# Cross-attention pipeline: PV matmuls and output scaling deferred by one slot, value rounding and transposing rescheduled, and two PSUM banks for the last units' probability transposes

A Trainium2 kernel in raw Bass, reviewed for correctness before it was run.

## The reference

~~~python
import numpy as np
import jax
import jax.numpy as jnp
def _softmax(x, axis=-1):
    return jax.nn.softmax(x, axis=axis)
def _gelu(x):
    return jax.nn.gelu(x, approximate=True)
def _silu(x):
    return jax.nn.silu(x)
def _sigmoid(x):
    return jax.nn.sigmoid(x)
def _layernorm(x, axis=-1, eps=1e-05):
    m = jnp.mean(x, axis=axis, keepdims=True)
    v = jnp.var(x, axis=axis, keepdims=True)
    return (x - m) / jnp.sqrt(v + eps)
def _scatter_add(tgt, idx, src, axis=0):
    return tgt.at[idx].add(src)
def _segment_sum(src, seg, n):
    return jax.ops.segment_sum(src, seg, n)
kernel_name = 'mk_perceiver_d1_seqx_r4_82c844'
def setup_inputs(seed: int=0):
    np.random.seed(seed)
    _w = jnp.asarray
    def _rec_inputs():
        import jax
        import jax.numpy as jnp
        _rk = jax.random.key(seed)
        x = 7.22e-05 + 1 * jax.random.normal(jax.random.fold_in(_rk, 1), (1, 256, 512), jnp.float32)
        _lenS = 256 - jax.random.randint(jax.random.fold_in(_rk, 7), (1,), 0, max(1, 256 // 4) + 1, jnp.int32)
        _lenS2 = 4096 - jax.random.randint(jax.random.fold_in(_rk, 8), (1,), 0, max(1, 4096 // 4) + 1, jnp.int32)
        _ctx_2048P = jax.random.normal(jax.random.fold_in(_rk, 11), (1, 16, 512), jnp.float32)
        _ctx_2048c = jax.random.dirichlet(jax.random.fold_in(_rk, 511), 0.3 * jnp.ones((16,), jnp.float32), (1, 4096))
        _ctx_2048t = jnp.einsum('bsk,bkd->bsd', _ctx_2048c, _ctx_2048P)
        _ctx_2048t = _ctx_2048t * jax.lax.rsqrt(jnp.mean(jnp.square(_ctx_2048t)) + 1e-12) * 0.953939
        ctx_2048 = -0.000514642 + 1.00011 * (_ctx_2048t + 0.3 * jax.random.normal(jax.random.fold_in(_rk, 611), (1, 4096, 512), jnp.float32))
        return (x, ctx_2048)
    x, ctx_2048 = _rec_inputs()
    def _L0_xattn_setup():
        import jax, jax.numpy as jnp
        import numpy as np
        D_MODEL = 512
        NUM_HEADS = 16
        HEAD_DIM = D_MODEL // NUM_HEADS
        def _fq_sym(x, axis):
            s = jnp.max(jnp.abs(x), axis=axis, keepdims=True) / 127.0
            s = jnp.maximum(s, 1e-08)
            q = jnp.clip(jnp.round(x / s), -127.0, 127.0) * s
            return x + jax.lax.stop_gradient(q - x)
        def _fq_unsigned(x, axis):
            s = jnp.max(x, axis=axis, keepdims=True) / 255.0
            s = jnp.maximum(s, 1e-08)
            q = jnp.clip(jnp.round(x / s), 0.0, 255.0) * s
            return x + jax.lax.stop_gradient(q - x)
        key = jax.random.key(seed)
        ks = jax.random.split(key, 8)
        B, N, M, C = (2, 512, 128, D_MODEL)
        return {'x': jax.random.normal(ks[0], (B, N, C), jnp.float32), 'cond': jax.random.normal(ks[1], (B, M, C), jnp.float32), 'Wq': jax.random.normal(ks[2], (C, C), jnp.float32) * 0.02, 'bq': jnp.zeros((C,), jnp.float32), 'Wkv': jax.random.normal(ks[3], (C, 2 * C), jnp.float32) * 0.02, 'bkv': jnp.zeros((2 * C,), jnp.float32), 'Wp': jax.random.normal(ks[4], (C, C), jnp.float32) * 0.02, 'bp': jnp.zeros((C,), jnp.float32)}
    _L0_xattn_all = _L0_xattn_setup()
    _L0_xattn_in = {k: v for k, v in _L0_xattn_all.items() if k in ('Wq', 'bq', 'Wkv', 'bkv', 'Wp', 'bp')}
    del _L0_xattn_all
    def _L0_attn_setup():
        import jax, jax.numpy as jnp
        import numpy as np
        D, NH, DH, DC, DCQ, DHR = (512, 16, 128, 128, 384, 64)
        B, L = (2, 512)
        ROPE_THETA = 10000.0
        def _rope(x):
            dim = x.shape[-1]
            seq = x.shape[1]
            inv_freq = 1.0 / ROPE_THETA ** (jnp.arange(0, dim, 2, dtype=jnp.float32) / dim)
            ang = jnp.arange(seq, dtype=jnp.float32)[:, None] * inv_freq[None, :]
            cos = jnp.concatenate([jnp.cos(ang), jnp.cos(ang)], -1)[None, :, None, :]
            sin = jnp.concatenate([jnp.sin(ang), jnp.sin(ang)], -1)[None, :, None, :]
            x1, x2 = (x[..., :dim // 2], x[..., dim // 2:])
            rot = jnp.concatenate([-x2, x1], -1)
            return x * cos + rot * sin
        key = jax.random.key(seed)
        ks = jax.random.split(key, 9)
        w = lambda k, shp: jax.random.normal(k, shp, jnp.float32) * 0.02
        return dict(x=jax.random.normal(ks[0], (B, L, D), jnp.float32), W_D_Q=w(ks[1], (D, DCQ)), W_U_Q=w(ks[2], (DCQ, NH * DH)), W_Q_R=w(ks[3], (DCQ, NH * DHR)), W_D_KV=w(ks[4], (D, DC)), W_U_K=w(ks[5], (DC, NH * DH)), W_K_R=w(ks[6], (D, NH * DHR)), W_U_V=w(ks[7], (DC, NH * DH)), W_O=w(ks[8], (NH * DH, D)))
    _L0_attn_all = _L0_attn_setup()
    _L0_attn_in = {k: v for k, v in _L0_attn_all.items() if k in ('W_D_Q', 'W_U_Q', 'W_Q_R', 'W_D_KV', 'W_U_K', 'W_K_R', 'W_U_V', 'W_O')}
    del _L0_attn_all
    def _L0_ffn_setup():
        import jax, jax.numpy as jnp
        import numpy as np
        ACT_BITS = 8
        EPS = 1e-05
        def act_quant(x, bits=ACT_BITS):
            qb = float(2 ** (bits - 1))
            scale = qb / jnp.clip(jnp.max(jnp.abs(x), axis=-1, keepdims=True), EPS)
            xq = jnp.clip(jnp.round(x * scale), -qb, qb - 1) / scale
            return x + jax.lax.stop_gradient(xq - x)
        def weight_quant(w):
            scale = 1.0 / jnp.clip(jnp.mean(jnp.abs(w)), EPS)
            wq = jnp.clip(jnp.round(w * scale), -1.0, 1.0) / scale
            return w + jax.lax.stop_gradient(wq - w)
        def fwht(x):
            shape = x.shape
            n = shape[-1]
            x = x.reshape(-1, n)
            h = 1
            while h < n:
                x = x.reshape(-1, n // (2 * h), 2, h)
                a, b = (x[..., 0, :], x[..., 1, :])
                x = jnp.stack([a + b, a - b], axis=-2).reshape(-1, n)
                h *= 2
            return (x * (1.0 / np.sqrt(n)).astype(np.float32)).reshape(shape)
        def bitlinear(x, w):
            return jnp.einsum('bsh,oh->bso', act_quant(x), weight_quant(w))
        def h_bitlinear(x, w):
            return jnp.einsum('bsh,oh->bso', act_quant(fwht(x)), weight_quant(w))
        key = jax.random.key(seed)
        k1, k2, k3, k4 = jax.random.split(key, 4)
        H, I = (512, 2048)
        B, S = (4, 512)
        std_in = 1.0 / np.sqrt(H)
        std_mid = 1.0 / np.sqrt(I)
        return {'x': jax.random.normal(k1, (B, S, H), dtype=jnp.float32), 'w_gate': jax.random.normal(k2, (I, H), dtype=jnp.float32) * std_in, 'w_up': jax.random.normal(k3, (I, H), dtype=jnp.float32) * std_in, 'w_down': jax.random.normal(k4, (H, I), dtype=jnp.float32) * std_mid}
    _L0_ffn_all = _L0_ffn_setup()
    _L0_ffn_in = {k: v for k, v in _L0_ffn_all.items() if k in ('w_gate', 'w_up', 'w_down')}
    del _L0_ffn_all
    return {'x': x, 'ctx_2048': ctx_2048, 'L0_xattn_Wq': _L0_xattn_in['Wq'], 'L0_xattn_bq': _L0_xattn_in['bq'], 'L0_xattn_Wkv': _L0_xattn_in['Wkv'], 'L0_xattn_bkv': _L0_xattn_in['bkv'], 'L0_xattn_Wp': _L0_xattn_in['Wp'], 'L0_xattn_bp': _L0_xattn_in['bp'], 'L0_attn_W_D_Q': _L0_attn_in['W_D_Q'], 'L0_attn_W_U_Q': _L0_attn_in['W_U_Q'], 'L0_attn_W_Q_R': _L0_attn_in['W_Q_R'], 'L0_attn_W_D_KV': _L0_attn_in['W_D_KV'], 'L0_attn_W_U_K': _L0_attn_in['W_U_K'], 'L0_attn_W_K_R': _L0_attn_in['W_K_R'], 'L0_attn_W_U_V': _L0_attn_in['W_U_V'], 'L0_attn_W_O': _L0_attn_in['W_O'], 'L0_ffn_w_gate': _L0_ffn_in['w_gate'], 'L0_ffn_w_up': _L0_ffn_in['w_up'], 'L0_ffn_w_down': _L0_ffn_in['w_down']}
def reference(x, ctx_2048, L0_xattn_Wq, L0_xattn_bq, L0_xattn_Wkv, L0_xattn_bkv, L0_xattn_Wp, L0_xattn_bp, L0_attn_W_D_Q, L0_attn_W_U_Q, L0_attn_W_Q_R, L0_attn_W_D_KV, L0_attn_W_U_K, L0_attn_W_K_R, L0_attn_W_U_V, L0_attn_W_O, L0_ffn_w_gate, L0_ffn_w_up, L0_ffn_w_down):
    import jax
    import jax.numpy as jnp
    def _L0_xattn_ref(x, cond, Wq, bq, Wkv, bkv, Wp, bp):
        import jax, jax.numpy as jnp
        import numpy as np
        D_MODEL = 512
        NUM_HEADS = 16
        HEAD_DIM = D_MODEL // NUM_HEADS
        def _fq_sym(x, axis):
            s = jnp.max(jnp.abs(x), axis=axis, keepdims=True) / 127.0
            s = jnp.maximum(s, 1e-08)
            q = jnp.clip(jnp.round(x / s), -127.0, 127.0) * s
            return x + jax.lax.stop_gradient(q - x)
        def _fq_unsigned(x, axis):
            s = jnp.max(x, axis=axis, keepdims=True) / 255.0
            s = jnp.maximum(s, 1e-08)
            q = jnp.clip(jnp.round(x / s), 0.0, 255.0) * s
            return x + jax.lax.stop_gradient(q - x)
        B, N, C = x.shape
        H, hd = (NUM_HEADS, HEAD_DIM)
        q = (x @ Wq + bq).reshape(1, B * N, H, hd)
        kv = (cond @ Wkv + bkv).reshape(1, -1, 2, H, hd)
        k, v = (kv[:, :, 0], kv[:, :, 1])
        scale = 1.0 / np.sqrt(hd).astype(np.float32)
        q = jnp.transpose(q * scale, (0, 2, 1, 3))
        k = jnp.transpose(k, (0, 2, 1, 3))
        v = jnp.transpose(v, (0, 2, 1, 3))
        q = _fq_sym(q, axis=-1)
        k = _fq_sym(k, axis=-1)
        v = _fq_sym(v, axis=2)
        attn = jnp.einsum('bhqd,bhkd->bhqk', q, k)
        attn = jax.nn.softmax(attn.astype(jnp.float32), axis=-1)
        attn = _fq_unsigned(attn, axis=-1)
        out = jnp.einsum('bhqk,bhkd->bhqd', attn, v)
        out = jnp.transpose(out, (0, 2, 1, 3)).reshape(B, N, C)
        return out @ Wp + bp
    def _L0_attn_ref(x, W_D_Q, W_U_Q, W_Q_R, W_D_KV, W_U_K, W_K_R, W_U_V, W_O):
        import jax, jax.numpy as jnp
        import numpy as np
        D, NH, DH, DC, DCQ, DHR = (512, 16, 128, 128, 384, 64)
        B, L = (2, 512)
        ROPE_THETA = 10000.0
        def _rope(x):
            dim = x.shape[-1]
            seq = x.shape[1]
            inv_freq = 1.0 / ROPE_THETA ** (jnp.arange(0, dim, 2, dtype=jnp.float32) / dim)
            ang = jnp.arange(seq, dtype=jnp.float32)[:, None] * inv_freq[None, :]
            cos = jnp.concatenate([jnp.cos(ang), jnp.cos(ang)], -1)[None, :, None, :]
            sin = jnp.concatenate([jnp.sin(ang), jnp.sin(ang)], -1)[None, :, None, :]
            x1, x2 = (x[..., :dim // 2], x[..., dim // 2:])
            rot = jnp.concatenate([-x2, x1], -1)
            return x * cos + rot * sin
        Bq, Lq, _ = x.shape
        qc = x @ W_D_Q
        q_base = (qc @ W_U_Q).reshape(Bq, Lq, NH, DH)
        q_rope = (qc @ W_Q_R).reshape(Bq, Lq, NH, DHR)
        c = x @ W_D_KV
        k_base = (c @ W_U_K).reshape(Bq, Lq, NH, DH)
        k_rope = (x @ W_K_R).reshape(Bq, Lq, NH, DHR)
        v = (c @ W_U_V).reshape(Bq, Lq, NH, DH)
        q_rope = _rope(q_rope)
        k_rope = _rope(k_rope)
        q = jnp.concatenate([q_base, q_rope], -1)
        k = jnp.concatenate([k_base, k_rope], -1)
        scale = DH ** (-0.5)
        scores = jnp.einsum('bqhd,bkhd->bhqk', q, k) * scale
        attn = jax.nn.softmax(scores, axis=-1)
        out = jnp.einsum('bhqk,bkhd->bqhd', attn, v).reshape(Bq, Lq, NH * DH)
        return out @ W_O
    def _L0_ffn_ref(x, w_gate, w_up, w_down):
        import jax, jax.numpy as jnp
        import numpy as np
        ACT_BITS = 8
        EPS = 1e-05
        def act_quant(x, bits=ACT_BITS):
            qb = float(2 ** (bits - 1))
            scale = qb / jnp.clip(jnp.max(jnp.abs(x), axis=-1, keepdims=True), EPS)
            xq = jnp.clip(jnp.round(x * scale), -qb, qb - 1) / scale
            return x + jax.lax.stop_gradient(xq - x)
        def weight_quant(w):
            scale = 1.0 / jnp.clip(jnp.mean(jnp.abs(w)), EPS)
            wq = jnp.clip(jnp.round(w * scale), -1.0, 1.0) / scale
            return w + jax.lax.stop_gradient(wq - w)
        def fwht(x):
            shape = x.shape
            n = shape[-1]
            x = x.reshape(-1, n)
            h = 1
            while h < n:
                x = x.reshape(-1, n // (2 * h), 2, h)
                a, b = (x[..., 0, :], x[..., 1, :])
                x = jnp.stack([a + b, a - b], axis=-2).reshape(-1, n)
                h *= 2
            return (x * (1.0 / np.sqrt(n)).astype(np.float32)).reshape(shape)
        def bitlinear(x, w):
            return jnp.einsum('bsh,oh->bso', act_quant(x), weight_quant(w))
        def h_bitlinear(x, w):
            return jnp.einsum('bsh,oh->bso', act_quant(fwht(x)), weight_quant(w))
        gate = bitlinear(x, w_gate)
        up = bitlinear(x, w_up)
        intermediate = jax.nn.silu(gate) * up
        return h_bitlinear(intermediate, w_down)
    x = x + _L0_xattn_ref(_layernorm(x, axis=-1), ctx_2048, L0_xattn_Wq, L0_xattn_bq, L0_xattn_Wkv, L0_xattn_bkv, L0_xattn_Wp, L0_xattn_bp)
    x = x + _L0_attn_ref(_layernorm(x, axis=-1), L0_attn_W_D_Q, L0_attn_W_U_Q, L0_attn_W_Q_R, L0_attn_W_D_KV, L0_attn_W_U_K, L0_attn_W_K_R, L0_attn_W_U_V, L0_attn_W_O)
    x = x + _L0_ffn_ref(_layernorm(x, axis=-1), L0_ffn_w_gate, L0_ffn_w_up, L0_ffn_w_down)
    return x
_drawn_inputs = setup_inputs
def setup_inputs(seed=0):
    import zlib
    import numpy as np
    out = dict(_drawn_inputs(seed))
    spreads = {'L0_xattn_bq': (0.0, 0.8), 'L0_xattn_bkv': (0.0, 0.1), 'L0_xattn_bp': (0.0, 0.1)}
    factors = {'L0_xattn_Wq': 7.542,
     'L0_attn_W_D_Q': 8.0,
     'L0_attn_W_U_Q': 8.0,
     'L0_attn_W_Q_R': 8.0,
     'L0_attn_W_D_KV': 3.481,
     'L0_attn_W_U_K': 8.0,
     'L0_attn_W_K_R': 8.0,
     'L0_attn_W_U_V': 3.523,
     'L0_attn_W_O': 3.539}
    for name, (base, spread) in spreads.items():
        noise = np.random.default_rng([zlib.crc32(name.encode()), seed]).standard_normal(out[name].shape)
        drawn = base * np.exp(spread * noise) if base else spread * noise
        out[name] = jnp.asarray(drawn.astype(out[name].dtype))
    for name, factor in factors.items():
        out[name] = (out[name] * factor).astype(out[name].dtype)
    return out
~~~

## The kernel before

This version passed the check below.

Parts that the change does not touch are left out, as marked.

~~~python
from contextlib import ExitStack
import math
import numpy as np
import concourse.bass as bass
from concourse import mybir
F32 = mybir.dt.float32
BF16 = mybir.dt.bfloat16
I32 = mybir.dt.int32
ALU = mybir.AluOpType
ACT = mybir.ActivationFunctionType
AX = mybir.AxisListType.X
P = 128
D = 512
N = 256
QT = N // P
M = 4096
KC = D // P
H, HD = 16, 32
G = 4
HG = H // G
TOK = 512
STEPS = M // TOK
SLOTS = 2 * HG
UNITS = H * QT
SCW = 1024
NCH = M // SCW
MAGIC = 12582912.0
EPS = 1e-5
LN255 = math.log(255.0)
BY_DVE = (0,)
NH, DH, DR = 16, 128, 64
DCQ, DCV = 384, 128
QC = DCQ // P
I = 2048
IB = I // P
def build(nc, x, ctxT, wkv, bkvT, wq, bq, wp, bp, wdq, wuq, wqr, wdkv, wuk, wkr, wuv, wo,
          wg, wu, wd, ident, identb, rotate, cosT, sinT, had, out):
    with ExitStack() as es:
        sk_dram = nc.dram_tensor("key_scales", [G, P, P], F32).ap()
        ARENA = 208896 // 4
        arena = es.enter_context(nc.sbuf_tensor("arena", [P, ARENA], F32))
# ... lines 42 to 71 left out
        def small(shape, dt=F32, name=[0]):
            name[0] += 1
            return es.enter_context(nc.sbuf_tensor(f"small{name[0]}", [P] + shape, dt))
# ... lines 75 to 110 left out
        vinv = small([G])
        smax = small([2, NCH])
        mfin = small([2])
        ebias = small([2])
        rsum = small([UNITS, 2])
        rtot = small([UNITS])
        rinv = small([UNITS])
        ps = es.enter_context(nc.psum_tensor("ps", [P, 8, 512], F32))
        def sem(name):
            return es.enter_context(nc.semaphore(name))
        ld_ctx = [sem(f"ld_ctx{j}") for j in range(STEPS)]
        ld_wkv = [sem("ld_wk"), sem("ld_wv")]
        ld_x, ld_wq, ld_const, ld_bq = sem("ld_x"), sem("ld_wq"), sem("ld_const"), sem("ld_bq")
        ld_skb = [sem(f"ld_skb{b}") for b in range(3)]
        st_sk = sem("st_sk")
        chain = sem("dve_chain")
        achain = sem("act_chain")
        s_std, s_xn, s_xnT, s_xnTe, s_q, s_qb, s_qT, s_qTe = (sem(n) for n in (
            "std_done", "xn_done", "xnT_psum", "xnT_sbuf", "q_psum", "qb_done", "qT_psum", "qT_sbuf"))
        s_var = sem("var_done")
        kmax, kscale, kinvs = sem("k_max"), sem("k_scale"), sem("k_inverse")
        kproj, kevac, kx, kxu, kbr, kbt, kbe = (sem(n) for n in (
            "k_projected", "k_evacuated", "k_turned", "k_scaled", "k_rounded", "k_back", "k_stored"))
        vscale, vunit, kunit = sem("v_scales"), sem("v_units"), sem("k_units")
        vproj, vevac, vabs, vint, vtr, vst = (sem(n) for n in (
            "v_projected", "v_evacuated", "v_absmax", "v_rounded", "v_turned", "v_stored"))
        skt, sktE = sem("sk_turned"), sem("sk_evacuated")
        scs, scu, mf, eb, ex, pr = (sem(n) for n in (
            "scores_psum", "scores_scaled", "max_done", "exp_bias", "exp_done", "p_rounded"))
        rt = sem("sum_done")
        tp, tdve, tact, pv, pvu = (sem(n) for n in (
            "p_turned", "pT_by_dve", "pT_by_act", "pv_psum", "pv_used"))
        off = o_ctx
        mla = {}
        for name, shape in (("dq", [KC, DCQ]), ("dkv", [KC, DCV]), ("kr", [KC, NH * DR]), ("qr", [QC, NH * DR]),
                            ("uk", [NH * DH]), ("uq", [QC, NH * DH]), ("uv", [NH * DH])):
            mla[name] = at(off, shape)
            off += 4 * int(np.prod(shape))
        assert off <= o_skb
        WCH = 2048
        wg32 = at(o_ctx + 8192, [KC, I])
        wu32 = at(o_ctx + 8192 + 32768, [KC, I])
# ... lines 153 to 201 left out
        ld_xr, ld_wp, ld_rope = sem("ld_xr"), sem("ld_wp"), sem("ld_rope")
        ld_wo, ld_g, ld_u, ld_d = sem("ld_wo"), sem("ld_gate"), sem("ld_up"), sem("ld_down")
        oxt, oxe, wpp, oxp, x1s = (sem(n) for n in ("ox_turned", "ox_stored", "wp_scaled", "ox_projected", "x1_done"))
        pj, pja, pjd, rp, rpu = (sem(n) for n in ("job_done", "job_by_act", "job_by_dve", "rotated", "rope_done"))
        sc2, nb2, ex2, pn2, pt2, pe2, av2, as2, wo2 = (sem(n) for n in (
            "scores2", "bias2", "exp2", "p2_scaled", "p2_turned", "p2_stored", "av2", "av2_stored", "wo2_done"))
        ones_s, wgs, wum, gq = sem("ones_set"), sem("w_summed"), sem("w_mean"), sem("gate_up_rounded")
        xis, xit, xie, gp, ga, gd = (sem(n) for n in (
            "xi_done", "xi_turned", "xi_stored", "gate_up_psum", "silu_done", "gated"))
        wda, wdm, wdsc, wdr, wdch = sem("down_abs"), sem("down_mean_psum"), sem("down_scale"), sem("down_rounded"), sem("pool_chain")
        fw, ut, ue, hp, ye, tis, tit, tie, dn, fin, st_out = (sem(n) for n in (
            "butterflies", "u_turned", "u_stored", "had_psum", "y_stored", "ti_done", "ti_turned", "ti_stored",
            "down_psum", "x3_done", "st_out"))
        def pairs(dst, w, src, kc, blocks):
            return [(dst[:, b:b + 2, :], [(lambda k, m=m: w(k, m), src, kc) for m in (b, b + 1)])
                    for b in range(0, blocks, 2)]
        def jobs():
# ... lines 219 to 229 left out
            for t in range(QT):
                for c in range(4):
                    out.append((v2[:, t, c * 512:(c + 1) * 512],
                                [(lambda k, t=t: qccT[:, QC, t * P:(t + 1) * P],
                                  lambda k, c=c: mla["uv"][:, c * 512:(c + 1) * 512], 1)]))
            return out
        JOBS = jobs()
        NJ = len(JOBS)
        KR0, QR0, UK0, UQ0, V0 = 2, 6, 10, 18, 26
        NROPE = NH // 2
        need_w = {0: ["dq"], 1: ["dkv"], KR0: ["kr"], QR0: ["qr"], UK0: ["uk"], UQ0: ["uq"], V0: ["uv"]}
        block = es.enter_context(nc.Block())
        SLOT0, SLOT_END = -SLOTS, UNITS + 2
        def tasks(s):
            g = (s + SLOTS) // SLOTS
            i = (s + SLOTS) % SLOTS
            return [(g, 2 * i), (g, 2 * i + 1)] if g < G else []
        def skb_half(h, half):
            return 2 * h + half
        @block.sync
        def _(sp):
            sp.dma_start(x_sb, x.rearrange("(t p) d -> p t d", p=P)).then_inc(ld_x, 16)
            sp.dma_start(id32[:, :], ident).then_inc(ld_const, 16)
            sp.dma_start(idb[:, :], identb).then_inc(ld_const, 16)
            sp.dma_start(bkv_sb[:, :], bkvT).then_inc(ld_const, 16)
# ... lines 255 to 263 left out
            for g in range(G):
# ... lines 265 to 270 left out
                for hh in range(HG):
                    for half in range(2):
                        n = skb_half(HG * g + hh, half)
                        if n >= 3:
                            h3, f3 = (n - 3) // 2, (n - 3) % 2
                            sp.wait_ge(scu, NCH * (2 * h3 + 1) + 2 * f3 + 2)
                        src = sk_dram[g].rearrange("(h t) p -> h (t p)", h=HG)[
                            hh:hh + 1, half * (M // 2):(half + 1) * (M // 2)]
                        sp.dma_start(skb[:, n % 3], src.partition_broadcast(P)).then_inc(ld_skb[n % 3], 16)
                    if hh == 0 and g + 1 < G:
                        sp.wait_ge(vproj, STEPS * (g + 1))
                        sp.dma_start(wkv_sb[:, 1], wkv[:, g + 1, 1]).then_inc(ld_wkv[1], 16)
            sp.wait_ge(vproj, STEPS * G)
            sp.wait_ge(vint, NCH * G)
            for name, src in (("dq", wdq), ("dkv", wdkv), ("kr", wkr), ("qr", wqr), ("uk", wuk), ("uq", wuq), ("uv", wuv)):
                sp.dma_start(mla[name], src).then_inc(ld_a[name], 16)
# ... lines 287 to 289 left out
            sp.dma_start(wo_sb, wo).then_inc(ld_wo, 16)
            sp.dma_start(wu32, wu).then_inc(ld_u, 16)
            sp.wait_ge(sc2, NH)
            sp.dma_start(wd32, wd).then_inc(ld_d, 16)
            for t in range(QT):
                sp.wait_ge(fin, t + 1)
                sp.dma_start(out.rearrange("(t p) d -> t p d", p=P)[t], x1[:, t, :]).then_inc(st_out, 16)
            sp.wait_ge(st_out, 16 * QT)
        def proj_bank(n):
            return 4 if n < 2 * STEPS and n % 2 else 7
        def turn_bank(n):
            return 3 if n < STEPS and n % 2 else 5
        @block.tensor
        def _(pe):
            pe.wait_ge(ld_const, 48)
            read = {}
            def free(bank):
                if bank in read:
                    pe.wait_ge(*read[bank])
            def turn_latents():
                for t in range(QT):
                    pe.wait_ge(s_xn, t + 1)
                    for k in range(KC):
                        last = pe.transpose(ps[:, t, k * P:(k + 1) * P], xn[:, t, k * P:(k + 1) * P], id32[:, :])
                    last.then_inc(s_xnT, 1)
# ... lines 315 to 329 left out
            def project(g, t, ks):
                v, j = t // STEPS, t % STEPS
                n = g * 2 * STEPS + t
                bank = proj_bank(n)
                if ks[0] == 0:
                    if g == 0 and not v:
                        pe.wait_ge(ld_ctx[j], 16)
                    if j == 0:
                        pe.wait_ge(ld_wkv[v], 16 * (g + 1))
                    free(bank)
                for k in ks:
                    last = pe.matmul(ps[:, bank, :], wkv_sb[:, v, k, :],
                                     ctx_sb[:, k, j * TOK:(j + 1) * TOK], start=(k == 0), stop=(k == KC - 1))
                if ks[-1] == KC - 1:
                    last.then_inc(vproj if v else kproj, 1)
                    read[bank] = (vevac if v else kevac, g * STEPS + j + 1)
            def turn_keys(g, j):
# ... lines 347 to 354 left out
                last.then_inc(kx, 1)
                read[bank] = (kxu, n + 1)
            def turn_back(g, j):
                if not 0 <= j < STEPS:
                    return
                free(6)
                n = g * STEPS + j
                pe.wait_ge(kbr, n + 1)
# ... lines 363 to 365 left out
                last.then_inc(kbt, 1)
                read[6] = (kbe, n + 1)
            def turn_scales(g, t):
                if t == STEPS + 3:
                    free(6)
                    pe.wait_ge(kxu, (g + 1) * STEPS)
                    pe.transpose(ps[:, 6, 0:P], skall[:, :], id32[:, :]).then_inc(skt, 1)
                    read[6] = (sktE, g + 1)
            def scores(u, c):
                h, t = u // QT, u % QT
                g, r = h // HG, 32 * (h % HG)
                n = u * NCH + c
                if u == 0 and c == 0:
                    pe.wait_ge(s_qTe, 1)
                if n >= 2:
                    pe.wait_ge(scu, n - 1)
                elif n == 1:
                    free(3)
                if c == 0:
                    pe.wait_ge(kbe, (g + 1) * STEPS)
                for b in range(2):
                    last = pe.matmul(ps[:, 2 * (n % 2) + b, :], qT[r:r + HD, g, t * P:(t + 1) * P],
                                     kT[r:r + HD, g % 2, c * SCW + b * 512:c * SCW + (b + 1) * 512],
                                     start=True, stop=True)
                last.then_inc(scs, 1)
            def turn_p(u, q):
                if q == 0:
                    pe.wait_ge(pr, u + 1)
                free(4)
                for b in range(8):
                    last = pe.transpose(ps[:, 4, :].bitcast(BF16)[:, b * P:(b + 1) * P],
                                        p_int[:, (8 * q + b) * P:(8 * q + b + 1) * P], idb[:, :])
                last.then_inc(tp, 1)
                read[4] = (tdve, u + 1) if q in BY_DVE else (tact, 3 * u + q)
            def values(u):
                h = u // QT
                g, r = h // HG, 32 * (h % HG)
                free(6)
                pe.wait_ge(tdve, u + 1)
                pe.wait_ge(tact, 3 * u + 3)
                pe.wait_ge(vst, NCH * (g + 1))
                for b in range(32):
                    last = pe.matmul(ps[:, 6, 0:HD], pT[:, b, :], vI[:, g % 2, b, r:r + HD],
                                     start=(b == 0), stop=(b == 31))
                last.then_inc(pv, 1)
                read[6] = (pvu, u + 1)
            def turn_values(g, c):
                free(6)
                pe.wait_ge(vint, NCH * g + c + 1)
                for b in range(8):
                    last = pe.transpose(ps[:, 6, :].bitcast(BF16)[:, b * P:(b + 1) * P],
                                        vb[:, c % 2, b * P:(b + 1) * P], idb[:, :])
                last.then_inc(vtr, 1)
                read[6] = (vst, NCH * g + c + 1)
            for s in range(SLOT0, SLOT_END):
                todo = tasks(s)
                now = 0 <= s < UNITS
                late = 0 <= s - 2 < UNITS
                if todo:
                    (g, t0), (_, t1) = todo
                    turn_keys(g, t0 - 1)
                if now:
                    scores(s, 0)
                if todo:
                    project(g, t0, [0])
                if late:
                    turn_p(s - 2, 0)
                if todo:
                    project(g, t0, [1])
                if now:
                    scores(s, 1)
                if todo:
                    project(g, t0, [2, 3])
                if late:
                    turn_p(s - 2, 1)
                if s == SLOT0:
                    turn_latents()
                if todo:
                    turn_back(g, t0 - 2)
                    turn_scales(g, t0)
                if now:
                    scores(s, 2)
                if todo:
                    project(g, t1, [0])
                if late:
                    turn_p(s - 2, 2)
                if todo:
                    turn_keys(g, t0)
                    project(g, t1, [1])
                if now:
                    scores(s, 3)
                if todo:
                    project(g, t1, [2, 3])
                if late:
                    turn_p(s - 2, 3)
                if s == SLOT0:
                    project_queries()
                if s == SLOT0 + 3:
                    turn_queries()
                if todo:
                    turn_back(g, t0 - 1)
                    turn_scales(g, t1)
                if now and s % SLOTS < 2:
                    for c in (2 * (s % SLOTS), 2 * (s % SLOTS) + 1):
                        turn_values(s // SLOTS, c)
                if late:
                    values(s - 2)
            for t in range(QT):
                pe.wait_ge(pvu, UNITS)
                for g in range(G):
                    last = pe.transpose(ps[:, t, g * P:(g + 1) * P], o_all[:, t, g * P:(g + 1) * P], id32[:, :])
                last.then_inc(oxt, 1)
            pe.wait_ge(wpp, G)
            for t in range(QT):
                pe.wait_ge(oxe, t + 1)
                for g in range(G):
                    last = pe.matmul(ps[:, 2 + t, :], oTx[:, g, t * P:(t + 1) * P], wp_sb[:, g, :],
                                     start=(g == 0), stop=(g == G - 1))
                last.then_inc(oxp, 1)
# ... lines 485 to 490 left out
            for n, (dst, products) in enumerate(JOBS):
# ... lines 492 to 496 left out
                if n >= 8:
                    pe.wait_ge(pjd if n % 2 else pja, (n - 8) // 2 + 1)
                width = 512 // len(products)
                for b, (lhs, rhs, kc) in enumerate(products):
# ... lines 501 to 507 left out
            for r in range(NROPE):
                raw = (krT if r < NROPE // 2 else qrT)[:, 2 * (r % (NROPE // 2)):2 * (r % (NROPE // 2)) + 2, :]
                for b in range(2):
                    last = pe.matmul(ps[:, r, b * N:(b + 1) * N], rot_sb, raw[:, b, :], start=True, stop=True)
# ... lines 512 to 626 left out
        def _(dve):
# ... lines 628 to 678 left out
            def key_inverse(g, j):
                if not 0 <= j < STEPS:
                    return
                dve.wait_ge(kscale, g * STEPS + j + 1)
                dve.reciprocal(kinv[:, :].rearrange("p (t h) -> p t h", t=4), scale_place(j)).then_inc(kinvs, 1)
            def key_units(g, j):
                if not 0 <= j < STEPS:
# ... lines 686 to 690 left out
            def max_values(g, j):
                if not 0 <= j < STEPS:
                    return
                dve.wait_ge(vevac, g * STEPS + j + 1)
                link(dve.tensor_reduce(vmax[:, j:j + 1], v32[:, j * TOK:(j + 1) * TOK], AX, ALU.max,
                                       apply_absolute_value=True))
                if j == STEPS - 1:
                    link(dve.tensor_reduce(sv[:, g:g + 1], vmax[:, :], AX, ALU.max))
                    link(dve.tensor_scalar(sv[:, g:g + 1], sv[:, g:g + 1], 1.0 / 127.0, 1e-8, ALU.mult, ALU.max))
                    dve.reciprocal(vinv[:, g:g + 1], sv[:, g:g + 1]).then_inc(vscale, 1)
            def scale_scores(u, c):
                h, n = u // QT, u * NCH + c
                half = skb_half(h, c // 2)
                dve.wait_ge(ld_skb[half % 3], 16 * (half // 3 + 1))
                dve.wait_ge(scs, n + 1)
                if c == 0 and u >= 2:
                    dve.wait_ge(pr, u - 1)
                if c == 0 and u < 2:
                    dve.wait_ge(s_qT, 1)
                a = (c % 2) * SCW
# ... lines 711 to 715 left out
            def score_max(u):
                dve.wait_ge(scu, (u + 1) * NCH)
                dve.tensor_reduce(mfin[:, u % 2:u % 2 + 1], smax[:, u % 2, :], AX, ALU.max).then_inc(mf, 1)
            def exp_bias(u):
                i = (u % QT) * H + u // QT
                dve.wait_ge(mf, u + 1)
                if u >= 2:
                    dve.wait_ge(ex, 2 * (u - 1))
                dve.tensor_scalar(ebias[:, u % 2:u % 2 + 1], mfin[:, u % 2:u % 2 + 1], nsq[:, i:i + 1], LN255,
                                  ALU.mult, ALU.add).then_inc(eb, 1)
            def exp_sum(u):
                dve.tensor_tensor(rtot[:, u:u + 1], rsum[:, u, 0:1], rsum[:, u, 1:2], ALU.add).then_inc(rt, 1)
            def round_p(u):
                dve.wait_ge(ex, 2 * u + 2)
                if u:
                    dve.wait_ge(tp, 4 * u)
                round_to(p_int, sc[:, u % 2, :], pr)
            def store_pT(u, q):
                n = 4 * u + q
                dve.wait_ge(tp, n + 1)
                if u:
                    dve.wait_ge(pv, u)
                dve.tensor_copy(pT[:, 8 * q:8 * q + 8, :].rearrange("p a b -> p (a b)").bitcast(I32),
                                ps[:, 4, :].bitcast(I32)).then_inc(tdve, 1)
            def store_out(u):
                h, t = u // QT, u % QT
                link(dve.reciprocal(rinv[:, u:u + 1], rtot[:, u:u + 1]))
                dve.wait_ge(pv, u + 1)
                dve.tensor_scalar(o_all[:, t, h * HD:(h + 1) * HD], ps[:, 6, 0:HD], rinv[:, u:u + 1], None,
                                  ALU.mult).then_inc(pvu, 1)
            dve.wait_ge(ld_x, 16)
            layernorm(x_sb, xn, 0)
            for s in range(SLOT0, SLOT_END):
                todo = tasks(s)
                now = 0 <= s < UNITS
                late = 0 <= s - 2 < UNITS
                g, t0 = todo[0] if todo else (0, 99)
                key_max(g, t0 - 1)
                if now:
                    scale_scores(s, 0)
                key_scale(g, t0 - 1)
                if late:
                    store_pT(s - 2, 0)
                key_inverse(g, t0 - 1)
                if now:
                    scale_scores(s, 1)
                key_units(g, t0 - 1)
                max_values(g, t0 - 1 - STEPS)
                if now:
                    scale_scores(s, 2)
                key_max(g, t0)
                if now:
                    scale_scores(s, 3)
                key_scale(g, t0)
                if now:
                    score_max(s)
                key_inverse(g, t0)
                if now:
                    exp_bias(s)
                key_units(g, t0)
                if 0 <= s - 1 < UNITS:
                    round_p(s - 1)
                    exp_sum(s - 1)
                max_values(g, t0 - STEPS)
                if t0 == 2 * STEPS - 2:
                    max_values(g, STEPS - 1)
                if late:
                    store_out(s - 2)
                if s == SLOT0 + 2:
                    round_queries()
            dve.wait_ge(ld_wp, 32)
            dve.wait_ge(ld_xr, 16)
            for g in range(G):
                dve.tensor_scalar(wp_sb[:, g, :], wp_sb[:, g, :], sv[:, g:g + 1], None, ALU.mult).then_inc(wpp, 1)
            for t in range(QT):
                link(dve.tensor_tensor(xr[:, t, :], xr[:, t, :], bp_sb, ALU.add))
            for t in range(QT):
                dve.wait_ge(oxp, t + 1)
                link(dve.tensor_tensor(x1[:, t, :], ps[:, 2 + t, :], xr[:, t, :], ALU.add))
            layernorm(x1, xn2, 1)
            for n in range(1, NJ, 2):
                dst, products = JOBS[n]
                dve.wait_ge(pj, n + 1)
                if len(products) == 2:
                    dve.tensor_copy(dst, ps[:, n % 8, :].rearrange("p (a b) -> p a b", a=2)).then_inc(pjd, 1)
                else:
                    dve.tensor_copy(dst, ps[:, n % 8, :]).then_inc(pjd, 1)
            dve.memset(ones, 1.0).then_inc(ones_s, 1)
            dve.wait_ge(ld_rope, 48)
            for r in range(NROPE):
                raw = (krT if r < NROPE // 2 else qrT)[:, 2 * (r % (NROPE // 2)):2 * (r % (NROPE // 2)) + 2, :]
                dve.wait_ge(rp, r + 1)
                link(dve.tensor_tensor(rtmp, ps[:, r, :].rearrange("p (a b) -> p a b", a=2),
# ... lines 809 to 812 left out
            def weights_chunk(i):
                k = i % KC
                w = (wg32, wu32)[i % 8 // KC][:, k, :]
                if i < 8:
                    if k == 0:
                        dve.wait_ge((ld_g, ld_u)[i // KC], 16)
                    dve.tensor_reduce(wsum[:, i:i + 1], w, AX, ALU.add, apply_absolute_value=True).then_inc(wgs, 1)
                else:
                    a = (i - 8) // KC
                    ternary(w, (wgb, wub)[a][k], winv[:, a:a + 1], gq)
# ... lines 823 to 911 left out
        def _(pool):
            def round_keys(g, j):
                if not 0 <= j < STEPS:
                    return
                n = g * STEPS + j
                k = k32[:, n % 2, :]
# ... lines 918 to 922 left out
                pool.tensor_scalar(kb[:, n % 2, :], k, 1.0, -MAGIC, ALU.mult, ALU.add).then_inc(kbr, 1)
            def round_values(g, c):
                n = NCH * g + c
                v = v32[:, c * SCW:(c + 1) * SCW]
                pool.wait_ge(vscale, g + 1)
                pool.tensor_scalar(v, v, vinv[:, g:g + 1], MAGIC, ALU.mult, ALU.add).then_inc(vunit, 1)
                pool.wait_ge(vunit, n + 1)
                if n >= 2:
                    pool.wait_ge(vtr, n - 1)
                pool.tensor_scalar(vb[:, c % 2, :], v, 1.0, -MAGIC, ALU.mult, ALU.add).then_inc(vint, 1)
            for s in range(SLOT0, SLOT_END):
                todo = tasks(s)
                if todo:
                    round_keys(todo[0][0], todo[0][1] - 1)
                if 0 <= s < UNITS and s % SLOTS < 2:
                    round_values(s // SLOTS, 2 * (s % SLOTS))
                if todo:
                    round_keys(todo[0][0], todo[0][1])
                if 0 <= s < UNITS and s % SLOTS < 2:
                    round_values(s // SLOTS, 2 * (s % SLOTS) + 1)
            n = 0
            pool.wait_ge(wdsc, 1)
            for k in range(4):
                w = wd32[:, k, :]
                pool.tensor_scalar(w, w, winv[:, 2:3], MAGIC, ALU.mult, ALU.add).then_inc(wdch, 1)
                pool.wait_ge(wdch, n + 1)
                pool.tensor_scalar(w, w, MAGIC + 1.0, MAGIC - 1.0, ALU.min, ALU.max).then_inc(wdch, 1)
                pool.wait_ge(wdch, n + 2)
                n += 2
                if k:
                    pool.wait_ge(wdr, k)
                pool.tensor_scalar(wdb[k], w, 1.0, -MAGIC, ALU.mult, ALU.add).then_inc(wdr, 1)
        @block.scalar
        def _(act):
# ... lines 957 to 959 left out
            def store_latents():
                for t in range(QT):
                    act.wait_ge(s_xnT, t + 1)
                    act.activation(xnT[:, :, t * P:(t + 1) * P], ps[:, t, :].rearrange("p (k a) -> p k a", k=KC),
                                   ACT.Copy).then_inc(s_xnTe, 1)
            def store_queries():
                act.wait_ge(s_qT, 1)
                act.activation(qT.rearrange("p g (t a) -> p g t a", t=QT),
                               ps[:, 2, :].bitcast(BF16).rearrange("p (t g a) -> p g t a", t=QT, g=G),
                               ACT.Copy).then_inc(s_qTe, 1)
            def store_projection(g, t):
                j = t % STEPS
                n = g * STEPS + j
                bank = proj_bank(g * 2 * STEPS + t)
                if t < STEPS:
                    act.wait_ge(kproj, n + 1)
                    if n >= 2:
                        act.wait_ge(kbr, n - 1)
                    act.activation(k32[:, n % 2, :], ps[:, bank, :], ACT.Identity,
                                   bias=bkv_sb[:, g:g + 1]).then_inc(kevac, 1)
                else:
                    act.wait_ge(vproj, n + 1)
                    if g and j == 0:
                        act.wait_ge(vint, NCH * g)
                    act.activation(v32[:, j * TOK:(j + 1) * TOK], ps[:, bank, :], ACT.Identity,
                                   bias=bkv_sb[:, G + g:G + g + 1]).then_inc(vevac, 1)
            def store_keys(g, t):
                if 2 <= t <= STEPS + 1:
                    act.wait_ge(kbt, g * STEPS + t - 1)
                    if g >= 2 and t == 2:
                        act.wait_ge(scs, NCH * SLOTS * (g - 1))
                    act.activation(kT[:, g % 2, (t - 2) * TOK:(t - 1) * TOK],
                                   ps[:, 6, :].bitcast(BF16)[:, 0:TOK], ACT.Copy).then_inc(kbe, 1)
                if t == STEPS + 3:
                    act.wait_ge(skt, g + 1)
                    if g:
                        act.wait_ge(st_sk, 16 * g)
                    act.activation(skT[:, :], ps[:, 6, 0:P], ACT.Copy).then_inc(sktE, 1)
            def exponentials(u, half):
                i = (u % QT) * H + u // QT
                act.wait_ge(eb, u + 1)
                part = sc[:, u % 2, half * (M // 2):(half + 1) * (M // 2)]
                act.activation(part, part, ACT.Exp, bias=ebias[:, u % 2:u % 2 + 1],
                               scale=sq[:, i:i + 1], accum_out=rsum[:, u, half:half + 1]).then_inc(ex, 1)
            def store_pT(u, q):
                act.wait_ge(tp, 4 * u + q + 1)
                if u:
                    act.wait_ge(pv, u)
                act.activation(pT[:, 8 * q:8 * q + 8, :].rearrange("p a b -> p (a b)"),
                               ps[:, 4, :].bitcast(BF16), ACT.Copy).then_inc(tact, 1)
            std(0)
            for s in range(SLOT0, SLOT_END):
                todo = tasks(s)
                now = 0 <= s < UNITS
                late = 0 <= s - 2 < UNITS
                if 0 <= s - 1 < UNITS:
                    exponentials(s - 1, 0)
                if todo:
                    store_projection(*todo[0])
                if late:
                    store_pT(s - 2, 1)
                if s == SLOT0:
                    store_latents()
                if 0 <= s - 1 < UNITS:
                    exponentials(s - 1, 1)
                if todo:
                    store_keys(*todo[0])
                if late:
                    store_pT(s - 2, 2)
                if todo:
                    store_projection(*todo[1])
                if late:
                    store_pT(s - 2, 3)
                if s == SLOT0 + 3:
                    store_queries()
                if todo:
                    store_keys(*todo[1])
                if now and s % SLOTS < 2:
                    g = s // SLOTS
                    for c in (2 * (s % SLOTS), 2 * (s % SLOTS) + 1):
                        act.wait_ge(vtr, NCH * g + c + 1)
                        if g >= 2 and c == 0:
                            act.wait_ge(pv, SLOTS * (g - 1))
                        act.activation(vI[:, g % 2, 8 * c:8 * c + 8, :].rearrange("p a b -> p (a b)"),
                                       ps[:, 6, :].bitcast(BF16), ACT.Copy).then_inc(vst, 1)
            act.wait_ge(scu, UNITS * NCH)
            act.dma_start(xr, x.rearrange("(t p) d -> p t d", p=P)).then_inc(ld_xr, 16)
            act.dma_start(wp_sb, wp).then_inc(ld_wp, 16)
            act.dma_start(bp_sb, bp.partition_broadcast(P)).then_inc(ld_wp, 16)
            act.dma_start(cos_sb, cosT).then_inc(ld_rope, 16)
            act.dma_start(sin_sb, sinT).then_inc(ld_rope, 16)
            act.wait_ge(pr, UNITS)
            act.dma_start(rot_sb, rotate).then_inc(ld_rope, 16)
            act.dma_start(had_sb, had).then_inc(ld_const, 16)
            for t in range(QT):
                act.wait_ge(oxt, t + 1)
                act.activation(oTx[:, :, t * P:(t + 1) * P], ps[:, t, :].rearrange("p (k a) -> p k a", k=G),
                               ACT.Copy).then_inc(oxe, 1)
            std(1)
            for t in range(QT):
                act.wait_ge(s_xnT, QT + t + 1)
                act.activation(xnT2[:, :, t * P:(t + 1) * P], ps[:, 4 + t, :].rearrange("p (k a) -> p k a", k=KC),
                               ACT.Copy).then_inc(s_xnTe, 1)
            for n in range(0, NJ, 2):
                dst, products = JOBS[n]
                act.wait_ge(pj, n + 1)
                if len(products) == 2:
                    act.activation(dst, ps[:, n % 8, :].rearrange("p (a b) -> p a b", a=2), ACT.Copy).then_inc(pja, 1)
                else:
                    act.activation(dst, ps[:, n % 8, :], ACT.Copy).then_inc(pja, 1)
            for i in range(NH + 1):
                if i < NH:
# ... lines 1072 to 1080 left out
                if h >= 0:
# ... lines 1082 to 1084 left out
                    act.activation(pT2[:, h % 2, :, :], ps[:, 2 + h % 2, :].rearrange("p (a b) -> p a b", a=QT),
                                   ACT.Copy).then_inc(pe2, 1)
            std(2)
            for t in range(QT):
                act.wait_ge(xit, t + 1)
                act.activation(xiT[:, :, t * P:(t + 1) * P],
                               ps[:, 4 + t, :].bitcast(BF16)[:, 0:D].rearrange("p (k a) -> p k a", k=KC),
                               ACT.Copy).then_inc(xie, 1)
            act.wait_ge(wum, 1)
            for n in range(QT * 4):
# ... lines 1095 to 1111 left out
            for n in range(8):
# ... lines 1113 to 1115 left out
                act.activation(uT[:, n % 2, :, :], ps[:, 4 + n % 2, :].rearrange("p (a b) -> p a b", a=4),
                               ACT.Copy).then_inc(ue, 1)
                if n:
                    store_y(n - 1)
            store_y(7)
            for t in range(QT):
                for half in range(2):
                    act.wait_ge(tit, 2 * t + half + 1)
                    act.activation(tiT[:, 8 * half:8 * half + 8, t * P:(t + 1) * P],
                                   ps[:, half, :].bitcast(BF16).rearrange("p (a b) -> p a b", a=8),
                                   ACT.Copy).then_inc(tie, 1)
def constants():
    f = np.float32
# ... lines 1129 to 1143 left out
def kernel(x, ctx_2048, L0_xattn_Wq, L0_xattn_bq, L0_xattn_Wkv, L0_xattn_bkv, L0_xattn_Wp, L0_xattn_bp,
# ... lines 1145 to 1166 left out
    for name, a in arrays.items():
        a = np.ascontiguousarray(a)
        fed["in_" + name] = a
        ins[name] = nc.dram_tensor("in_" + name, a.shape, mybir.dt.from_np(a.dtype), kind="ExternalInput").ap()
    out = nc.dram_tensor("out_y", (N, D), F32, kind="ExternalOutput").ap()
# ... lines 1172 to 1175 left out
~~~

## The change

The change takes stalls out of the slot loop. The PV product of a unit moves from the end of its transpose slot to just after the first scores of the next slot, with `store_out` following on VectorE and the reciprocal of the row sum prepared ahead in `out_scale`. Value rounding on GpSimd is gathered into the first slot of each group, and the value transposes and their stores are spread over the middle and end of two slots. For the last eight units bank 5, no longer used by key transposes, alternates with bank 4 for the transposed probabilities.

~~~diff
--- before.py
+++ after.py
@@ -136,9 +136,9 @@
             "v_projected", "v_evacuated", "v_absmax", "v_rounded", "v_turned", "v_stored"))
         skt, sktE = sem("sk_turned"), sem("sk_evacuated")
         scs, scu, mf, eb, ex, pr = (sem(n) for n in (
             "scores_psum", "scores_scaled", "max_done", "exp_bias", "exp_done", "p_rounded"))
-        rt = sem("sum_done")
+        rt, ri = sem("sum_done"), sem("sum_inverse")
         tp, tdve, tact, pv, pvu = (sem(n) for n in (
             "p_turned", "pT_by_dve", "pT_by_act", "pv_psum", "pv_used"))
         off = o_ctx
         mla = {}
@@ -238,9 +238,9 @@
         KR0, QR0, UK0, UQ0, V0 = 2, 6, 10, 18, 26
         NROPE = NH // 2
         need_w = {0: ["dq"], 1: ["dkv"], KR0: ["kr"], QR0: ["qr"], UK0: ["uk"], UQ0: ["uq"], V0: ["uv"]}
         block = es.enter_context(nc.Block())
-        SLOT0, SLOT_END = -SLOTS, UNITS + 2
+        SLOT0, SLOT_END = -SLOTS, UNITS + 3
         def tasks(s):
             g = (s + SLOTS) // SLOTS
             i = (s + SLOTS) % SLOTS
             return [(g, 2 * i), (g, 2 * i + 1)] if g < G else []
@@ -298,8 +298,10 @@
         def proj_bank(n):
             return 4 if n < 2 * STEPS and n % 2 else 7
         def turn_bank(n):
             return 3 if n < STEPS and n % 2 else 5
+        def p_bank(u, q):
+            return 5 if u >= UNITS - SLOTS and q % 2 else 4
         @block.tensor
         def _(pe):
             pe.wait_ge(ld_const, 48)
             read = {}
@@ -390,14 +392,15 @@
                 last.then_inc(scs, 1)
             def turn_p(u, q):
                 if q == 0:
                     pe.wait_ge(pr, u + 1)
-                free(4)
+                bank = p_bank(u, q)
+                free(bank)
                 for b in range(8):
-                    last = pe.transpose(ps[:, 4, :].bitcast(BF16)[:, b * P:(b + 1) * P],
+                    last = pe.transpose(ps[:, bank, :].bitcast(BF16)[:, b * P:(b + 1) * P],
                                         p_int[:, (8 * q + b) * P:(8 * q + b + 1) * P], idb[:, :])
                 last.then_inc(tp, 1)
-                read[4] = (tdve, u + 1) if q in BY_DVE else (tact, 3 * u + q)
+                read[bank] = (tdve, u + 1) if q in BY_DVE else (tact, 3 * u + q)
             def values(u):
                 h = u // QT
                 g, r = h // HG, 32 * (h % HG)
                 free(6)
@@ -425,8 +428,10 @@
                     (g, t0), (_, t1) = todo
                     turn_keys(g, t0 - 1)
                 if now:
                     scores(s, 0)
+                if 0 <= s - 3 < UNITS:
+                    values(s - 3)
                 if todo:
                     project(g, t0, [0])
                 if late:
                     turn_p(s - 2, 0)
@@ -439,8 +444,10 @@
                 if late:
                     turn_p(s - 2, 1)
                 if s == SLOT0:
                     turn_latents()
+                if now and s % SLOTS < 2:
+                    turn_values(s // SLOTS, 2 * (s % SLOTS))
                 if todo:
                     turn_back(g, t0 - 2)
                     turn_scales(g, t0)
                 if now:
@@ -465,12 +472,9 @@
                 if todo:
                     turn_back(g, t0 - 1)
                     turn_scales(g, t1)
                 if now and s % SLOTS < 2:
-                    for c in (2 * (s % SLOTS), 2 * (s % SLOTS) + 1):
-                        turn_values(s // SLOTS, c)
-                if late:
-                    values(s - 2)
+                    turn_values(s // SLOTS, 2 * (s % SLOTS) + 1)
             for t in range(QT):
                 pe.wait_ge(pvu, UNITS)
                 for g in range(G):
                     last = pe.transpose(ps[:, t, g * P:(g + 1) * P], o_all[:, t, g * P:(g + 1) * P], id32[:, :])
@@ -724,8 +728,11 @@
                 dve.tensor_scalar(ebias[:, u % 2:u % 2 + 1], mfin[:, u % 2:u % 2 + 1], nsq[:, i:i + 1], LN255,
                                   ALU.mult, ALU.add).then_inc(eb, 1)
             def exp_sum(u):
                 dve.tensor_tensor(rtot[:, u:u + 1], rsum[:, u, 0:1], rsum[:, u, 1:2], ALU.add).then_inc(rt, 1)
+            def out_scale(u):
+                dve.wait_ge(rt, u + 1)
+                dve.reciprocal(rinv[:, u:u + 1], rtot[:, u:u + 1]).then_inc(ri, 1)
             def round_p(u):
                 dve.wait_ge(ex, 2 * u + 2)
                 if u:
                     dve.wait_ge(tp, 4 * u)
@@ -735,12 +742,12 @@
                 dve.wait_ge(tp, n + 1)
                 if u:
                     dve.wait_ge(pv, u)
                 dve.tensor_copy(pT[:, 8 * q:8 * q + 8, :].rearrange("p a b -> p (a b)").bitcast(I32),
-                                ps[:, 4, :].bitcast(I32)).then_inc(tdve, 1)
+                                ps[:, p_bank(u, q), :].bitcast(I32)).then_inc(tdve, 1)
             def store_out(u):
                 h, t = u // QT, u % QT
-                link(dve.reciprocal(rinv[:, u:u + 1], rtot[:, u:u + 1]))
+                dve.wait_ge(ri, u + 1)
                 dve.wait_ge(pv, u + 1)
                 dve.tensor_scalar(o_all[:, t, h * HD:(h + 1) * HD], ps[:, 6, 0:HD], rinv[:, u:u + 1], None,
                                   ALU.mult).then_inc(pvu, 1)
             dve.wait_ge(ld_x, 16)
@@ -753,8 +760,10 @@
                 key_max(g, t0 - 1)
                 if now:
                     scale_scores(s, 0)
                 key_scale(g, t0 - 1)
+                if 0 <= s - 3 < UNITS:
+                    store_out(s - 3)
                 if late:
                     store_pT(s - 2, 0)
                 key_inverse(g, t0 - 1)
                 if now:
@@ -775,13 +784,12 @@
                 key_units(g, t0)
                 if 0 <= s - 1 < UNITS:
                     round_p(s - 1)
                     exp_sum(s - 1)
+                    out_scale(s - 1)
                 max_values(g, t0 - STEPS)
                 if t0 == 2 * STEPS - 2:
                     max_values(g, STEPS - 1)
-                if late:
-                    store_out(s - 2)
                 if s == SLOT0 + 2:
                     round_queries()
             dve.wait_ge(ld_wp, 32)
             dve.wait_ge(ld_xr, 16)
@@ -931,16 +939,16 @@
                     pool.wait_ge(vtr, n - 1)
                 pool.tensor_scalar(vb[:, c % 2, :], v, 1.0, -MAGIC, ALU.mult, ALU.add).then_inc(vint, 1)
             for s in range(SLOT0, SLOT_END):
                 todo = tasks(s)
+                if 0 <= s < UNITS and s % SLOTS == 0:
+                    for c in range(3):
+                        round_values(s // SLOTS, c)
                 if todo:
                     round_keys(todo[0][0], todo[0][1] - 1)
-                if 0 <= s < UNITS and s % SLOTS < 2:
-                    round_values(s // SLOTS, 2 * (s % SLOTS))
-                if todo:
                     round_keys(todo[0][0], todo[0][1])
-                if 0 <= s < UNITS and s % SLOTS < 2:
-                    round_values(s // SLOTS, 2 * (s % SLOTS) + 1)
+                if 0 <= s < UNITS and s % SLOTS == 0:
+                    round_values(s // SLOTS, 3)
             n = 0
             pool.wait_ge(wdsc, 1)
             for k in range(4):
                 w = wd32[:, k, :]
@@ -1005,9 +1013,15 @@
                 act.wait_ge(tp, 4 * u + q + 1)
                 if u:
                     act.wait_ge(pv, u)
                 act.activation(pT[:, 8 * q:8 * q + 8, :].rearrange("p a b -> p (a b)"),
-                               ps[:, 4, :].bitcast(BF16), ACT.Copy).then_inc(tact, 1)
+                               ps[:, p_bank(u, q), :].bitcast(BF16), ACT.Copy).then_inc(tact, 1)
+            def store_values(g, c):
+                act.wait_ge(vtr, NCH * g + c + 1)
+                if g >= 2 and c == 0:
+                    act.wait_ge(pv, SLOTS * (g - 1))
+                act.activation(vI[:, g % 2, 8 * c:8 * c + 8, :].rearrange("p a b -> p (a b)"),
+                               ps[:, 6, :].bitcast(BF16), ACT.Copy).then_inc(vst, 1)
             std(0)
             for s in range(SLOT0, SLOT_END):
                 todo = tasks(s)
                 now = 0 <= s < UNITS
@@ -1021,8 +1035,10 @@
                 if s == SLOT0:
                     store_latents()
                 if 0 <= s - 1 < UNITS:
                     exponentials(s - 1, 1)
+                if now and s % SLOTS < 2:
+                    store_values(s // SLOTS, 2 * (s % SLOTS))
                 if todo:
                     store_keys(*todo[0])
                 if late:
                     store_pT(s - 2, 2)
@@ -1034,15 +1050,9 @@
                     store_queries()
                 if todo:
                     store_keys(*todo[1])
                 if now and s % SLOTS < 2:
-                    g = s // SLOTS
-                    for c in (2 * (s % SLOTS), 2 * (s % SLOTS) + 1):
-                        act.wait_ge(vtr, NCH * g + c + 1)
-                        if g >= 2 and c == 0:
-                            act.wait_ge(pv, SLOTS * (g - 1))
-                        act.activation(vI[:, g % 2, 8 * c:8 * c + 8, :].rearrange("p a b -> p (a b)"),
-                                       ps[:, 6, :].bitcast(BF16), ACT.Copy).then_inc(vst, 1)
+                    store_values(s // SLOTS, 2 * (s % SLOTS) + 1)
             act.wait_ge(scu, UNITS * NCH)
             act.dma_start(xr, x.rearrange("(t p) d -> p t d", p=P)).then_inc(ld_xr, 16)
             act.dma_start(wp_sb, wp).then_inc(ld_wp, 16)
             act.dma_start(bp_sb, bp.partition_broadcast(P)).then_inc(ld_wp, 16)
~~~

## The check

The check is the build for the chip, then a run in the instruction-level simulator with its race detector on. The run must end, and the outputs must be finite and agree with the reference within bounds. The ways it can end:

A. it passes
B. a data race: two accesses to the same memory (SBUF, PSUM or DRAM) that nothing orders, a PSUM bank conflict among them
C. a semaphore race: a wait that different increments can meet, or an increment or clear that is not ordered with a wait and can change what the wait sees
D. deadlock or hang: instructions wait on each other for ever, whether the build finds the cycle, the simulator stops, or the run times out
E. NaN or inf turns up in an output or on the way
F. wrong values: finite, but they differ from the reference by more than the check allows
G. a read of memory that was never written or still holds another tile's data, or an access out of bounds
H. the build refuses the kernel: no space, an operand or instruction that the hardware rules do not allow, or a check of the builder such as low-precision accumulation
I. the chip stops the program with an error

## The review, before the run

Constants: SLOTS = 8, UNITS = 32, NCH = 4. Slots now run from -8 to 34.

**Loop end.** `values(s - 3)` and `store_out(s - 3)` reach unit 31 in slot 34. `late` still ends at slot 33, so `turn_p(31, *)` and `store_pT(31, *)` are issued there. `pvu` reaches 32, which is what `pe.wait_ge(pvu, UNITS)` needs.

**pT (single buffer).** In slot s, PE issues `values(s-3)` before `turn_p(s-2, 0)`. `store_pT(u)` waits `pv >= u`, and `values(u-1)` makes that count. `values(u)` waits `tdve >= u+1` and `tact >= 3u+3`, both produced in slot u+2, one slot earlier. No overwrite in flight and no cycle.

**Bank 6.** It serves `values`, `turn_values`, `turn_back` and `turn_scales`.
- Each writer calls `free(6)` and then records its own reader, so the chain follows PE program order.
- Slot 8g+1 on PE: values, turn_values(g,2), turn_back(0), turn_back(1), turn_values(g,3).
- ACT reads in the matching order: store_values(g,2), store_keys(2), store_keys(3), store_values(g,3).
- DVE's `store_out(s-3)` sits before `store_pT(s-2,0)`. It needs only `values(s-3)`, which waits on nothing DVE issues later.
- The accumulation of 32 matmuls is not interleaved with another write to bank 6.

**Banks 4 and 5.** `p_bank` gives 5 only for u >= 24 and odd q, so from slot 26.
- The last key transpose into bank 5 left `read[5] = (kxu, 32)`, met long before.
- After that, q=2 waits `tdve >= u+1`, q=3 waits `tact >= 3u+1`, and the next q=0 waits `tact >= 3u+2`.
- Each count names the right reader, and both `store_pT` functions read `p_bank(u, q)`.
- PE and a reader never share a bank at one time. The later use of banks 4 and 5 follows `pvu >= 32`, which implies `tact >= 96`.

**GpSimd order (least trusted).** In slot 8g it runs chunks 0, 1, 2, then the keys, then chunk 3.
- Chunk 2 waits `vtr >= 4g+1`, given by `turn_values(g,0)` in the middle of PE slot 8g. That needs `vint >= 4g+1` (chunk 0, done) and `pvu >= s-2` (`store_out` in the same slot, before anything that depends on GpSimd).
- In slot 8g `turn_back` does nothing, so PE is not waiting for keys queued behind chunk 2.
- `round_keys(g+1, 0)` comes next, so `kbr` for it does not depend on chunk 3.
- Chunk 3 waits `vtr >= 4g+2`, from `turn_values(g,1)` at the end of PE slot 8g.
- `round_keys(g+1, 1)` and the later keys wait behind it, and PE and ACT need the first of them in slot 8g+1. No cycle.
- With `todo` empty in slot 24, all four chunks still run.

**vb, v32, vI.**
- `vb[:, c % 2]` is rewritten only when chunk c-2 is turned.
- The next group's `v32` write still waits `vint >= NCH * g`.
- `vI[:, g % 2]` for g >= 2 waits `pv >= 8(g-1)`. The last read is `values(8g-9)`, in slot 8g-6.
- `values(8g)` runs in slot 8g+3 and waits `vst >= 4g+4`; chunk 3 is stored in slot 8g+1.

**Row sums.** `exp_sum` follows `round_p`, which waits for both exponentials. `out_scale` waits `rt >= u+1`, and `store_out` waits `ri >= u+1`. Each `rinv` column is written once. VectorE alone increments both semaphores, so no wait can be met by a foreign increment.

**Tail reuse of the arena.** ACT's closing loads run after `store_pT(31,3)`, with `pv >= 31` and `tp = 128` observed, as before. `vint >= 16` still follows `vtr >= 14`, and PE has issued `values(21)` by then in both versions. The aliases of the layout, which is not shown, keep the ordering they had.

**Numerics and build.** The arithmetic is the same, only reordered. One semaphore is added to roughly 120, below the 256 on the core, of which some are reserved. Operand shapes and dtypes are unchanged.

Chances: A 0.89, B 0.04, C 0.01, D 0.03, E 0.005, F 0.015, G 0.005, H 0.004, I 0.001.

Forecast: A.

## The result

The version passed the check.

## Which parts matter

Each of these was run through the same check:

- the change without its part at lines 739 to 757 (from `ps[:, 4, :].bitcast(I32)).then_inc(tdve, 1)`) of the kernel before: deadlocked ("DeadlockException: Deadlock detected! / simulate(): machine quiescent with 10 timeline(s) still parked — deadlock: /   core 0 I-4875: parked on SemWait { wait: SyncWait { sync_type: semaphore, id: 150, ant_name: Some("scores_psum"), wait_mode: sem_ge_imm, wait_value: Some(15), wait_reg: None }, receive_overhead_ns: 7 }")
- the change without its part at lines 1009 to 1044 (from `ps[:, 4, :].bitcast(BF16), ACT.Copy).then_inc(tact, 1)`) of the kernel before: deadlocked ("DeadlockException: Deadlock detected! / simulate(): machine quiescent with 10 timeline(s) still parked — deadlock: /   core 0 I-469: parked on SemWait { wait: SyncWait { sync_type: semaphore, id: 147, ant_name: Some("v_stored"), wait_mode: sem_ge_imm, wait_value: Some(3), wait_reg: None }, receive_overhead_ns: 12 }")

## Why

Bank 6 carries most of the risk. `values`, `turn_values`, `turn_back` and `turn_scales` all write it, each calls `free(6)`, and each then records its reader in `read[6]`. The chain moves on only if every reader exists and stands on its engine in an order that matches PE. Both runs with a part left out broke that condition.

**PE order against ACT order.** In slot 1, `todo` is `(1, 2), (1, 3)`.
- PE issues `turn_values(0, 2)`, which sets `read[6]` to `(vst, 3)`, and next `turn_back(1, 0)`, whose `free(6)` waits for that 3.
- In the full version ACT runs `store_values(s // SLOTS, 2 * (s % SLOTS))` before `store_keys(*todo[0])`, so `vst` reaches 3 first.
- The run without lines 1009 to 1044 keeps the old ACT code, with both value stores at the end of the slot.
- There `store_keys(1, 2)` stands ahead of the third value store and waits `kbt >= 9`, the increment of `turn_back(1, 0)`.
- PE stands at `turn_back(1, 0)` and needs the value store behind ACT's wait. Each waits for the other.

The tool names `v_stored` with wait value 3, the value counted here. In slot 0 the old order does no harm, because `turn_back` and `store_keys` do nothing there.

**The reader of `values`.** `values(0)` runs in slot 3 and sets `read[6]` to `(pvu, 1)`. Only `store_out` increments `pvu`.
- The run without lines 739 to 757 lacks the new call `store_out(s - 3)`, while the old call stays deleted. By that line range no call remains.
- On PE in slot 3, `values(0)` and `scores(3, 1)` come first, then `turn_back(1, 4)` with `free(6)`, then `scores(3, 2)`. PE stops at `free(6)`.
- VectorE stands at `scale_scores(3, 2)`, where n is 14, and waits for `scs` 15. This matches the printed `scores_psum` wait of 15.

This is a missing increment, not a cycle. By reading, `store_out` may stand early in the slot because `values(s - 3)` precedes `turn_p(s - 2, 0)` on PE and waits only for counts from earlier slots and for its own `free(6)`.

**The single `pT` buffer.** `store_pT(u)` waits `pv >= u`, and `values(u - 1)` is issued before `turn_p(u, 0)`. Placing `values` after `turn_p(s - 2, 1)` would leave PE waiting for a `tdve` that itself waits for that `pv` (not run).

**Banks 4 and 5.** `p_bank` gives 5 only for odd q from unit 24 on. `read[bank]` names the reader, and ACT reads `ps[:, p_bank(u, q), :]`. VectorE handles only q = 0, so its own `p_bank` edit never changes the bank. An ACT reader left on bank 4 would read the wrong transposes for odd q (not run alone; the second run stopped in slot 1, long before slot 26).

**Row sums.** The reciprocal waits `rt >= u + 1`, and `store_out` waits `ri >= u + 1` before using `rinv` as a pointer scalar. The Trainium skill, in "VectorE: DVE Perf Modes", says such a read by the very next VectorE instruction, with no semaphore, came back stale on trn2; here other VectorE instructions stand between the reciprocal and `store_out`. Omitting either wait was not run.

**GpSimd.** Chunk 2 waits `vtr >= 4g + 1`, from the middle of PE slot 8g. Chunk 3 waits `4g + 2`, from its end. Neither needs a key rounded behind the waiting chunk. Leaving `turn_values(g, 0)` at the slot end, or altering the GpSimd order, was not run.

No run left out the GpSimd regrouping, `SLOT_END` or the second bank alone. By the code, with `SLOT_END` at `UNITS + 2` neither `values(31)` nor `store_out(31)` would be issued, and `pe.wait_ge(pvu, UNITS)` would not be met. Nothing shown settles whether the new order is faster.

## On a chip

The pass says nothing about time, so whether the deferral shortens the kernel is open; nothing shown measures it. The Trainium skill's PSUM page says that two engines on one bank and quadrant at once raise an error on the chip, so the order on banks 4, 5 and 6 must come from the semaphores traced above; no chip run is shown.

## The review in hindsight

The forecast was right. The deciding step was the comparison on bank 6: PE's "values, turn_values(g,2), turn_back(0), turn_back(1), turn_values(g,3)" against ACT's "store_values(g,2), store_keys(2), store_keys(3), store_values(g,3)". The run that kept the old ACT order deadlocked at exactly that point, on `v_stored` 3.

The second support was placing `store_out(s-3)` before `store_pT(s-2,0)` and noting that it needs nothing VectorE issues later. The run without that call stopped in slot 3, by the trace above at `free(6)`, long before the final `pe.wait_ge(pvu, UNITS)` that the review cites under the loop end; the review also names `pvu >= s-2` under the GpSimd order.

The place named least trusted, the GpSimd order, was argued with the right counts, but no run shown leaves it out. The claims about banks 4 and 5 and about `ri` likewise rest on reading and on the pass of the whole version.

## What to carry to other kernels

When work that shares one PSUM bank is moved on the producing engine, write out the new order of writers and the order of their readers on each other engine, and compare them trip by trip; here, moving the writers without the ACT readers closed a cycle in slot 1. When a call moves to another slot, check that its increments still exist, since a bank's next writer may wait for them long before any final count does. A value passed between two instructions of VectorE still needs a semaphore wait that covers it or an explicit drain.
